# A change to a kernel

A Trainium2 kernel in raw Bass. Each change is traced through the code before it is run; then its result is given, and at the end why.

## The inputs

From the reference program:

~~~python
kernel_name = 'mk_adaln_ffn_d2_seqx_r8_9e7c70'
~~~

The reference program's inputs, by name, type and shape:

~~~text
x: float32 [32, 32, 256]
itok_B_1_198: int32 [32]
itok_B_0_7: int32 [32]
L0_cond_weights: float32 [200, 32, 32]
L0_ffn_ln1_w: float32 [256]
L0_ffn_ln2_w: float32 [256]
L0_ffn_wq: float32 [256, 2048]
L0_ffn_wk: float32 [256, 512]
L0_ffn_wv: float32 [256, 512]
L0_ffn_wo: float32 [2048, 256]
L0_ffn_qnorm_w: float32 [2048]
L0_ffn_knorm_w: float32 [512]
L0_ffn_router_w: float32 [256, 8]
L0_ffn_router_bias: float32 [8]
L0_ffn_wg: float32 [8, 256, 128]
L0_ffn_wu: float32 [8, 256, 128]
L0_ffn_wd: float32 [8, 128, 256]
L1_cond_weights: float32 [8, 32, 32]
L1_ffn_gate_w: float32 [16, 256]
L1_ffn_gate_b: float32 [16]
L1_ffn_w1_shared: float32 [256, 176]
L1_ffn_w2_shared: float32 [176, 256]
L1_ffn_w3_shared: float32 [256, 176]
L1_ffn_w1_routed: float32 [16, 256, 176]
L1_ffn_w2_routed: float32 [16, 176, 256]
L1_ffn_w3_routed: float32 [16, 256, 176]
~~~

## The kernel

This version passes the check below. Parts that the changes do not touch are left out, as marked.

~~~python
import concourse.bass as bass
from concourse import mybir
from contextlib import ExitStack
F32 = mybir.dt.float32
F32R = mybir.dt.float32r
BF16 = mybir.dt.bfloat16
I32 = mybir.dt.int32
U32 = mybir.dt.uint32
ALU = mybir.AluOpType
ACT = mybir.ActivationFunctionType
AX = mybir.AxisListType
P = 128
BANK = 512
def adaln_moe_program(nc, x, idx01, cw0, lnw12, wq, wk, wv, wo, qn_w, kn_w,
# ... lines 15 to 17 left out
                      c_iotar, c_iotab, c_steps, c_hi, out):
    B, C, D = x.shape
    BT = P // C
    T = B // BT
    NT = B * C
    KD = D // P
# ... lines 24 to 29 left out
    E1 = gate_wT.shape[1]
    HID = w1r.shape[2]
    HC = HID // 2
    NH = NT // BANK
    EPS = 1e-6
    SCALE = float(DH) ** -0.5
    QK = H + KV
    NPIECE = (H + 2 * KV) * DH // BANK
    NWO = H * D // 1024
    TOPK0, TOPK1 = 2, 4
    NONE = -3.25e38
    TK = T * TOPK1
    NB = (NT * TOPK1 + E1 * (P - 1)) // P
    NBT = -(-NB // T) * T
# ... lines 44 to 51 stand in the diff
            return ctx.enter_context(nc.sbuf_tensor(name, shape, dt))
        def sem(name):
            return top.enter_context(nc.semaphore(name))
        bank = [top.enter_context(nc.psum_tensor(f"bank{i}", [P, BANK], F32)) for i in range(4)]
        qbanks = top.enter_context(nc.psum_tensor("qbanks", [P, 4, BANK], F32))
        xin = sb("xin", [P, T, D])
        x1 = sb("x1", [P, T + 1, D])
        wbd1 = sb("wbd1", [P, T, P])
        ident = sb("ident", [P, P])
# ... lines 61 to 63 left out
        gbias = sb("gbias", [P, E1])
# ... lines 65 to 70 left out
        gw = sb("gw", [P, KD, E1])
# ... lines 72 to 75 left out
        junkx = sb("junkx", [P, D], BF16)
        padrow = sb("padrow", [P, NBT])
# ... lines 78 to 80 left out
        iotab = sb("iotab", [P, NBT], BF16)
        steps = sb("steps", [P, T])
        hi = sb("hi", [P, TK], BF16)
# ... lines 84 to 89 left out
        wo_h = sb("wo_h", [P, H, D], F32R, ph1)
        raw = ExitStack()
        wo_raw = sb("wo_raw", [P, H, D], F32, raw)
        raw.close()
        wo_l = sb("wo_l", [P, H, D], F32R, ph1)
# ... lines 95 to 101 left out
        hn = sb("hn", [P, D], F32, ph1)
# ... lines 103 to 121 left out
        ph2 = ExitStack()
# ... lines 123 to 125 left out
        wd_s = sb("wd_s", [P, E0, D], F32, dense)
        wA_h = [sb(f"wA_h{i}", [P, KD, P], F32R, dense) for i in range(2)]
        wA_l = [sb(f"wA_l{i}", [P, KD, P], F32R, dense) for i in range(2)]
        wB_h = [sb(f"wB_h{i}", [P, KD, P], F32R, dense) for i in range(2)]
        wB_l = [sb(f"wB_l{i}", [P, KD, P], F32R, dense) for i in range(2)]
        wC_h = [sb(f"wC_h{i}", [P, D], F32R, dense) for i in range(2)]
        wC_l = [sb(f"wC_l{i}", [P, D], F32R, dense) for i in range(2)]
        sel0 = sb("sel0", [P, E0, P], BF16, dense)
        combT = sb("combT", [P, NT], BF16, dense)
        comb3 = sb("comb3", [P, T, 3 * E0], BF16, dense)
        dense.close()
# ... lines 137 to 143 stand in the diff
        prod1 = [sb(f"prod1_{i}", [P, HID], F32, sparse) for i in range(2)]
        act1 = [sb(f"act1_{i}", [P, HID], F32, sparse) for i in range(2)]
        aT = [sb(f"aT{i}", [P, 2, P], F32, sparse) for i in range(2)]
        bhot = sb("bhot", [P, TK, NBT], BF16, sparse)
        bt3 = sb("bt3", [P, NBT, E1], F32, sparse)
        sparse.close()
        under_w2 = sb("under_w2", [P, 2 * NPIECE * KD * BANK], F32, ph2)
        w2_s = sb("w2_s", [P, 2, E1, D], F32, ph2)
        dense = ExitStack()
        outT = sb("outT", [P, KD, NT], F32, dense)
        hn2 = outT[:, :, :].rearrange("p k n -> p (k n)").rearrange("p (t d) -> p t d", d=D)
        featT_h = sb("featT_h", [P, KD, NT], F32R, dense)
        featT_l = sb("featT_l", [P, KD, NT], F32R, dense)
        dense.close()
# ... lines 158 to 168 stand in the diff
        ws2 = sb("ws2", [P, 2, D], F32, ph2)
        EM = max(E0, E1)
        sig = sb("sig", [P, T * EM], F32, ph2)
        score = sb("score", [P, T * EM], F32, ph2)
        top8 = sb("top8", [P, T, 8], F32, ph2)
        rest = sb("rest", [P, T * EM], F32, ph2)
        total = sb("total", [P, T], F32, ph2)
        comb = sb("comb", [P, T * EM], F32, ph2)
        gate_s = sb("gate_s", [P, BANK], F32, ph2)
        prod = sb("prod", [P, BANK], F32, ph2)
        act = sb("act", [P, 2, BANK], F32, ph2)
        dense = ExitStack()
        sigT = sb("sigT", [E0, NT], F32, dense)
        dense.close()
        act_h = sb("act_h", [P, 4, BANK], F32R, ph2)
# ... lines 184 to 186 left out
        mp = sb("mp", [P, T, E1], F32, ph2)
        gt = sb("gt", [P, E1, T], F32, ph2)
        maskb = sb("maskb", [P, (T + 1) * E1], BF16, ph2)
        topp = sb("topp", [P, T, 8], F32, ph2)
        nblk = sb("nblk", [P, E1], F32, ph2)
        cend = sb("cend", [P, E1], F32, ph2)
        cst = sb("cst", [P, E1], F32, ph2)
        unit = sb("unit", [P, E1], F32, ph2)
        posi = sb("posi", [P, TK], I32, ph2)
        bi = sb("bi", [P, TK], I32, ph2)
# ... lines 197 to 203 stand in the diff
        gidx = sb("gidx", [P, NBT], I32, ph2)
        btab = sb("btab", [P, NBT], I32, ph2)
        ph2.close()
        s_x = [sem("x_tile0_loaded"), sem("x_rest_loaded")]
        s_idx = sem("idx_loaded")
        s_cst = sem("ident_lnw_loaded")
        s_tab = [sem("table_parts_k_loaded"), sem("table_parts_q_loaded")]
        s_msk = sem("mask_loaded")
        s_cst2 = sem("router_loaded")
# ... lines 213 to 218 left out
        s_zero = sem("wbd0_and_pads_zeroed")
# ... lines 220 to 300 left out
        s_feat = sem("feature_rows_stored")
# ... lines 302 to 308 left out
        s_xg = [sem(f"block_rows_gathered{j}") for j in range(RING)]
        s_xT = sem("block_transposed")
        s_xc = sem("block_copied")
        s_gu = sem("block_first_products")
        s_h1 = sem("block_h1_taken")
        s_prod = sem("block_h1_h2")
        s_act1 = sem("block_act_ready")
        s_aT = sem("block_act_transposed")
        s_ac = sem("block_act_copied")
# ... lines 318 to 324 stand in the diff
        s_saT = sem("shared_act_transposed")
        s_sac = sem("shared_act_copied")
        s_sD = sem("shared_down_done")
        s_sy = sem("shared_rows_ready")
        s_fin = sem("out_rows_ready")
        s_out = sem("out_stored")
        block = top.enter_context(nc.Block())
        qv = qbanks[:, :, :].rearrange("p b n -> p (b n)")
        bT, bK, bV, bP = bank[0], bank[1], bank[2], bank[3]
        X0, X1, X2, X3 = bank
        tr_bank = [X0, X1, X0, qbanks[:, 3, :], X0]
        o_bank = [X0, X1, X2, qbanks[:, 0, :]]
        end_bank = [X0, X1, X2, X3]
# ... lines 338 to 343 left out
        def back_bank(t):
            return back_banks[t % 3][:, 0:D]
        bank_pair = [X0, X1]
        down_bank = [X2, X3]
        def chunk_weights(c):
            return (wg_s[:, bass.ds(c, 1), :, :].rearrange("p a k n -> p (a k) n"),
                    wu_s[:, bass.ds(c, 1), :, :].rearrange("p a k n -> p (a k) n"),
                    wd_s[:, bass.ds(c, 1), :].rearrange("p a n -> p (a n)"))
        @block.sync
        def _(sp):
            sp.dma_start(idx[:], idx01).then_inc(s_idx, 16)
            sp.dma_start(xin[:, 0, :], x_v[:, 0, :]).then_inc(s_x[0], 16)
            def load_piece(n):
                if n < NPIECE:
                    src = [wk, wv][n] if n < 2 else wq[:, (n - 2) * BANK:(n - 1) * BANK]
                    sp.dma_start(wqkv[:, n, :, :], src.rearrange("(k p) n -> p k n", p=P)).then_inc(s_wst[n], 16)
# ... lines 360 to 363 left out
            def row_to_all(v):
                return v.rearrange("(a n) -> a n", a=1).broadcast_to([P, v.shape[0]])
# ... lines 366 to 385 left out
            for src, dst in ((c_padrow, padrow), (c_steps, steps)):
                sp.dma_start(dst[:], src).then_inc(s_cst3, 16)
            for src, dst in ((c_ltri, ltri), (c_ones, ones), (c_iotar, iotar), (c_iotab, iotab), (c_hi, hi)):
                sp.dma_start(dst[:], src.bitcast(BF16)).then_inc(s_cst3, 16)
            sp.wait_ge(s_q, 4 * T)
            half = E0 // 2
            for lo, s in ((0, s_w0[0]), (half, s_w0[1])):
                e = slice(lo, lo + half)
                sp.dma_start(wg_s[:, e], wg[e].rearrange("e (k p) i -> p e k i", p=P)).then_inc(s, 16)
# ... lines 395 to 400 stand in the diff
                sp.dma_start(w13[:, k, :, 0:HID], w1r[:, r, :].rearrange("e p c -> p e c")).then_inc(s_w1, 16)
                sp.dma_start(w13[:, k, :, HID:], w3r[:, r, :].rearrange("e p c -> p e c")).then_inc(s_w1, 16)
                sp.dma_start(w2_s[0:HC, k, :, :], w2r[:, c, :].rearrange("e c d -> c e d")).then_inc(s_w1, 16)
            sp.dma_start(ws13[:, :, 0:HID], w1s.rearrange("(k p) c -> p k c", p=P)).then_inc(s_w1, 16)
            sp.dma_start(ws13[:, :, HID:], w3s.rearrange("(k p) c -> p k c", p=P)).then_inc(s_w1, 16)
# ... lines 406 to 417 stand in the diff
            sp.wait_ge(s_out, 16 * T)
        @block.tensor
        def _(pe):
            def passes(dst, lh, ll, rh, rl, start, stop):
                pe.matmul(dst, lh, rh, start=start, stop=False)
                pe.matmul(dst, lh, rl, start=False, stop=False)
                return pe.matmul(dst, ll, rh, start=False, stop=stop)
            def cond0(lo, hi):
                for t in range(lo, hi):
                    if t >= 4:
                        pe.wait_ge(s_res, t - 3)
                    pe.matmul(qbanks[:, t % 4, 0:D], wbd0[:, t, :], xin[:, t, :],
# ... lines 430 to 445 left out
            def scores(g):
                if g == 0:
                    pe.matmul(X1[:], identb[:], mask[:], start=True, stop=False)
                for a in range(BT):
                    u = (g * BT + a) * C
                    last = pe.matmul(X1[:, u:u + C], qT[:, a, g, :, :].rearrange("p r c -> p (r c)"), kT[:, g, a, :],
# ... lines 452 to 454 left out
            def probs_T():
                for g in range(KV):
                    last = pe.transpose(X1[:, g * P:(g + 1) * P],
# ... lines 458 to 467 left out
            def output(lo, hi, par):
                for h in range(lo, hi):
                    last = passes(X3[:, 0:D], oT_h[par][:, h, :, :].rearrange("p a c -> p (a c)"),
# ... lines 471 to 594 left out
            def features1(t):
# ... lines 596 to 600 left out
                pe.matmul(qbanks[:, 2 + t % 2, 0:D], wbd1[:, t, :], x1[:, t, :], start=True, stop=True)
                for k in range(KD):
                    last = pe.matmul(b[:, k, :], x1[:, t, k * P:(k + 1) * P], wbd1[:, t, :], start=True, stop=True)
                last.then_inc(s_fT[1], 1)
            def logits1(t):
                pe.wait_ge(s_fc, t + 1)
                for k in range(KD):
                    last = pe.matmul(X2[:, t * E1:(t + 1) * E1], ft[:, t, k, :], gw[:, k, :],
# ... lines 609 to 630 left out
            def mixture():
# ... lines 632 to 641 left out
                def gate(q, n, first):
                    if n % 2 == 0:
                        pe.wait_ge(s_wsl, 2 * q + n // 2 + 1)
                    if not (first and n == 0):
                        pe.wait_ge(s_fst, 4 * q + n)
                    half_product(bT, wA_h[n // 2], wA_l[n // 2], n % 2).then_inc(s_G, 1)
                def up(q, n, first):
                    if not (first and n == 0):
# ... lines 650 to 657 left out
                def weights(q, n, first):
                    if not (first and n < 2):
                        pe.wait_ge(s_act, 4 * q + n - 1)
                    r = slice(n % 2 * BANK, (n % 2 + 1) * BANK)
                    pe.matmul([bV, bP][n % 2][:], sel0[:, bass.ds(2 * q + n // 2, 1), :].rearrange("p a n -> p (a n)"),
# ... lines 663 to 704 left out
            def ranks():
                r = X0[:, 0:(T + 1) * E1]
                pe.wait_ge(s_mask, 1)
                pe.matmul(r, ltri[:], maskb[:], start=True, stop=False)
                for n in range(1, T + 1):
                    last = pe.matmul(r[:, n * E1:], ones[:], maskb[:, 0:(T + 1 - n) * E1], start=False, stop=n == T)
                last.then_inc(s_rank, 1)
            def slots(half):
                pe.wait_ge(s_hot, half + 1)
                for i in range(half * TK // 2, (half + 1) * TK // 2):
                    last = pe.matmul(X1[:, 0:2 * NBT], rhot[:, i, :], mov[:, i, :, :].rearrange("p a n -> p (a n)"),
                                     start=i == 0, stop=i == TK - 1)
                if half:
                    last.then_inc(s_slot, 1)
            def block_T(i):
                pe.wait_ge(s_xg[i % RING], 16 * (i // RING + 1))
                for k in range(KD):
                    last = pe.transpose(qbanks[:, i % 2, k * P:(k + 1) * P], xg[i % RING][:, k * P:(k + 1) * P], ident[:])
                last.then_inc(s_xT, 1)
            def block_expert(i):
                return pe.value_load(btab[0:1, i:i + 1], min_val=0, max_val=E1 - 1)
            def block_first(i, e):
                pe.wait_ge(s_xc, i + 1)
                for k in range(KD):
                    last = pe.matmul(qbanks[:, 2 + i % 2, 0:2 * HID], xT[i % 2][:, k, :],
                                     w13[:, k, bass.ds(e, 1), :].rearrange("p a n -> p (a n)"),
# ... lines 731 to 738 left out
            def block_down(i, e):
                pe.wait_ge(s_ac, i + 1)
                if i >= 2:
                    pe.wait_ge(s_y, i - 1)
                for k in range(2):
                    last = pe.matmul(down_bank[i % 2][:, 0:D], aT[i % 2][0:HC, k, :],
                                     w2_s[0:HC, k, bass.ds(e, 1), :].rearrange("p a n -> p (a n)"),
# ... lines 746 to 777 left out
            def shared_down(t):
# ... lines 779 to 781 left out
                for k in range(2):
                    last = pe.matmul(X3[:, 0:D], aT[t % 2][0:HC, k, :], ws2[0:HC, k, :], start=k == 0, stop=k == 1)
# ... lines 784 to 823 left out
        def _(act_e):
# ... lines 825 to 832 left out
            def squares0(lo, hi):
                for t in range(lo, hi):
# ... lines 835 to 837 left out
                    nc.scalar.activation(junkx[:], x1[:, t, :], ACT.Square,
                                         accum_out=ssq[:, t:t + 1]).then_inc(s_ssq, 1)
# ... lines 840 to 854 left out
            def q_squares(t, n, mid):
# ... lines 856 to 858 left out
                nc.scalar.activation(junk[:, n, :], qbanks[:, n, :], ACT.Square,
                                     accum_out=qkss[:, n:n + 1]).then_inc(s_qss, 1)
            def kv(t, par, mid):
# ... lines 862 to 864 left out
                nc.scalar.activation(junk[:, 4, :], X2[:], ACT.Square, accum_out=qkss[:, 4:5]).then_inc(s_kss, 1)
# ... lines 866 to 874 left out
            def step(t, par, q=True, mid=True, wo=True, t0=False, end=False):
# ... lines 876 to 899 left out
                def probs_copy():
                    act_e.wait_ge(s_pT, t)
                    nc.scalar.activation(pT[:, :, :].rearrange("p g n -> p (g n)"), X1[:], ACT.Copy).then_inc(s_pTc, 1)
# ... lines 903 to 919 left out
                if wo:
                    act_e.wait_ge(s_x1, t - 1)
                    act_e.wait_ge(s_ssq, t + T - 2)
                    u = bass.ds(t - 2, 1)
                    nc.scalar.activation(junkx[:], x1[:, u, :].rearrange("p a d -> p (a d)"),
                                         ACT.Square, accum_out=ssq[:, u]).then_inc(s_ssq, 1)
# ... lines 926 to 958 left out
            def run_mixture():
# ... lines 960 to 970 left out
                def pair(q, first, second, more):
                    for n in range(4):
                        s = 4 * q + n
                        if first and n == 0:
                            sigmoid(1)
                        act_e.wait_ge(s_G, s + 1)
                        if not (first and n == 0):
                            act_e.wait_ge(s_prd, s)
                        nc.scalar.activation(gate_s[:], bT[:], ACT.Silu).then_inc(s_fst, 1)
                        if first and n == 1:
                            comb_copy()
                        if n:
                            high(q, n - 1, not first)
                        elif not first:
                            high(q - 1, 3, not second)
                        if n == 0:
                            split_ab(2 * q + 1, 1, not first)
                        if n == 1:
                            split_c(2 * q, 0, not first)
                        if n == 2 and more:
                            split_ab(2 * q + 2, 0, True)
                        if n == 3:
                            split_c(2 * q + 1, 1, not first)
# ... lines 994 to 1008 left out
            def slot_rows():
                act_e.wait_ge(s_slot, 1)
                nc.scalar.activation(hi128[:], X1[:, NBT:2 * NBT], ACT.Copy, scale=float(P)).then_inc(s_hi, 1)
# ... lines 1012 to 1015 left out
            def experts():
                def group(i, n=RING, more=RING):
# ... lines 1018 to 1027 left out
                with act_e.Fori(1, NB // RING) as q:
                    group(RING * q)
                lo = NB // RING * RING
# ... lines 1031 to 1041 left out
            def shared_rows(t):
                act_e.wait_ge(s_sD, t + 1)
                nc.scalar.activation(xin[:, t, :], X3[:, 0:D], ACT.Copy).then_inc(s_sy, 1)
# ... lines 1045 to 1052 left out
            nc.scalar.activation(junkx[:], x1[:, T - 1, :], ACT.Square,
                                 accum_out=ssq[:, T - 1:T]).then_inc(s_ssq, 1)
# ... lines 1055 to 1059 left out
            nc.scalar.activation(sig[:, 0:T * E1], X2[:, 0:T * E1], ACT.Sigmoid).then_inc(s_sig[1], 1)
# ... lines 1061 to 1071 left out
        def _(pool):
            nc.gpsimd.memset(mhalf[:], -0.5).then_inc(s_zero, 1)
            nc.gpsimd.memset(wbd0[:], 0.0).then_inc(s_zero, 1)
            nc.gpsimd.memset(x1[:, T, :], 0.0).then_inc(s_zero, 1)
            nc.gpsimd.memset(rms[:, T:T + 1], 0.0).then_inc(s_zero, 1)
            def gather(m, t, s):
                nc.gpsimd.indirect_dma_start(
                    crows[:, m, t, :], None, [cw0, cw1][m].rearrange("s c d -> (s c) d"),
                    bass.IndirectOffsetOnAxis(ap=cidx[:, m, t:t + 1].bitcast(U32), axis=0),
# ... lines 1081 to 1090 left out
            def split_ab(c, j):
                pool.wait_ge(s_wsh, c + 1)
                wa_s, wb_s, _ = chunk_weights(c)
                nc.gpsimd.tensor_tensor(wA_l[j][:], wa_s, wA_h[j][:].bitcast(F32), ALU.subtract)
                nc.gpsimd.tensor_tensor(wB_l[j][:], wb_s, wB_h[j][:].bitcast(F32),
                                        ALU.subtract).then_inc(s_wsl, 1)
# ... lines 1097 to 1099 left out
            def sum_rows(lo, hi):
                pool.wait_ge(s_x1, hi)
                for t in range(lo, hi):
                    nc.gpsimd.tensor_tensor(xin[:, t, :], xin[:, t, :], x1[:, t, :], ALU.add).then_inc(s_xs, 1)
            def step(t, par, q=True, mid=True, k=True, end=False):
                if q and k:
# ... lines 1106 to 1108 left out
                    nc.gpsimd.tensor_tensor(qk[:, H:QK, 0:2 * HALF], qk[:, H:QK, 0:2 * HALF], rot[:, H:QK, :],
                                            ALU.add).then_inc(s_krot, 1)
# ... lines 1111 to 1115 left out
                if q:
                    for i in range(2):
                        r = slice(i * H // 2, (i + 1) * H // 2)
                        pool.wait_ge(s_qpost, 2 * t + i + 1)
                        nc.gpsimd.tensor_tensor(qk[:, r, 0:2 * HALF], qk[:, r, 0:2 * HALF], rot[:, r, :],
                                                ALU.add).then_inc(s_qrot, 1)
# ... lines 1122 to 1124 left out
            nc.gpsimd.tensor_tensor(qk[:, H:QK, 0:2 * HALF], qk[:, H:QK, 0:2 * HALF], rot[:, H:QK, :],
                                    ALU.add).then_inc(s_krot, 1)
# ... lines 1127 to 1143 left out
            def run_mixture():
                q_all = E0 // 2
                def split_c(c, j):
                    pool.wait_ge(s_wch, c + 1)
                    nc.gpsimd.tensor_tensor(wC_l[j][:], chunk_weights(c)[2], wC_h[j][:].bitcast(F32),
                                            ALU.subtract).then_inc(s_wcl, 1)
                def low(q, n):
                    pool.wait_ge(s_ah, 4 * q + n + 1)
                    nc.gpsimd.tensor_tensor(act_l[:, n, :], act[:, n % 2, :], act_h[:, n, :].bitcast(F32),
                                            ALU.subtract).then_inc(s_al, 1)
                def pair(q, first, more):
                    if not first:
# ... lines 1156 to 1160 left out
                    if more:
                        split_ab(2 * q + 2, 0)
                    low(q, 2)
                    split_c(2 * q + 1, 1)
                pair(0, True, True)
                with pool.Fori(1, q_all - 1) as q:
                    pair(q, False, True)
                pair(q_all - 1, False, False)
                low(q_all - 1, 3)
# ... lines 1170 to 1188 stand in the diff
                    if i + RING + 3 < NB:
                        block_gather(i + RING + 3)
                    block_scatter(i)
            run_mixture()
            for t in range(T):
                pool.wait_ge(s_sh, t + 1)
                nc.gpsimd.tensor_tensor(act1[t % 2][:], h1[t % 2][:], prod1[t % 2][:], ALU.mult).then_inc(s_sact, 1)
            experts()
        @block.vector
        def _(dve):
            chain = [0]
            def then(ins):
                chain[0] += 1
                ins.then_inc(s_dve, 1)
                dve.wait_ge(s_dve, chain[0])
            V = nc.vector
            dve.wait_ge(s_idx, 16 * 2)
            V.tensor_scalar(cidx[:], idx[:], float(C), rowno[:, 0:1], ALU.mult, ALU.add).then_inc(s_cidx, 1)
            def piece_low(n):
                dve.wait_ge(s_wh, n + 1)
                if n < NPIECE:
                    V.tensor_tensor(wqkv_l[:, n, :, :], wqkv[:, n, :, :], wqkv_h[:, n, :, :].bitcast(F32),
                                    ALU.subtract).then_inc(s_wl, 1)
                else:
                    r = slice(4 * (n - NPIECE), 4 * (n - NPIECE) + 4)
                    V.tensor_tensor(wo_l[:, r, :], wo_raw[:, r, :], wo_h[:, r, :].bitcast(F32),
                                    ALU.subtract).then_inc(s_wl, 1)
# ... lines 1216 to 1219 left out
            def rows0(lo, hi):
                for t in range(lo, hi):
                    dve.wait_ge(s_c0, t + 1)
                    V.tensor_copy(x1[:, t, :], qbanks[:, t % 4, 0:D]).then_inc(s_res, 1)
            dve.wait_ge(s_zero, 4)
# ... lines 1225 to 1229 left out
            V.tensor_scalar(rms[:, 0:1], ssq[:, 0:1], 1.0 / D, EPS, ALU.mult, ALU.add).then_inc(s_ms, 1)
            dve.wait_ge(s_rms, 1)
            V.tensor_scalar(hn[:], x1[:, 0, :], rms[:, 0:1], None, ALU.mult).then_inc(s_hn, 1)
            piece_low(1)
            def tables(h0, h1):
                for lo_d, hi_d in ((0, HALF), (HALF, 0)):
                    last = V.tensor_tensor(wb[:, h0:h1, lo_d:lo_d + HALF], wa[:, h0:h1, hi_d:hi_d + HALF],
                                           sinT[:, lo_d:lo_d + HALF].unsqueeze(1).broadcast_to([P, h1 - h0, HALF]),
                                           ALU.mult)
                then(last)
                then(V.tensor_tensor(wa[:, h0:h1, 0:2 * HALF], wa[:, h0:h1, 0:2 * HALF],
                                     cosT[:, :].unsqueeze(1).broadcast_to([P, h1 - h0, 2 * HALF]), ALU.mult))
            def straight(r, src, h0, h1):
                V.scalar_tensor_tensor(qk[:, h0:h1, :].rearrange("p h d -> p (h d)"), src, r,
                                       wa[:, h0:h1, :].rearrange("p h d -> p (h d)"), ALU.mult, ALU.mult)
            def swapped(r, src, h0, h1):
                sv = src.rearrange("p (h d) -> p h d", d=DH)
                for lo, hi in ((0, HALF), (HALF, 0)):
                    last = V.scalar_tensor_tensor(rot[:, h0:h1, lo:lo + HALF], sv[:, :, hi:hi + HALF], r,
                                                  wb[:, h0:h1, lo:lo + HALF], ALU.mult, ALU.mult)
# ... lines 1250 to 1254 left out
            def rows_low(t):
                dve.wait_ge(s_hTh, t + 1)
                for k in range(KD):
                    last = V.scalar_tensor_tensor(hT_l[:, k, :], X2[:, k * P:(k + 1) * P], lnw[:, 0, k:k + 1],
                                                  hT_h[:, k, :].bitcast(F32), ALU.mult, ALU.subtract)
                last.then_inc(s_hTl, 1)
            def mean_squares(lo, hi):
                dve.wait_ge(s_ssq, T + hi)
                V.tensor_scalar(rms[:, lo:hi], ssq[:, lo:hi], 1.0 / D, EPS, ALU.mult, ALU.add).then_inc(s_ms, 1)
            def scaled_rows(lo, hi):
                dve.wait_ge(s_rms, 3 + max(0, lo - (T - 3)))
                for t in range(lo, hi):
                    V.tensor_scalar(hn2[:, t, :], x1[:, t, :], rms[:, t:t + 1], None, ALU.mult).then_inc(s_hn2, 1)
            def features_low(t):
# ... lines 1269 to 1271 left out
                for k in range(KD):
                    last = V.scalar_tensor_tensor(featT_l[:, k, r], b[:, k, :], lnw[:, 1, k:k + 1],
                                                  featT_h[:, k, r].bitcast(F32), ALU.mult, ALU.subtract)
                last.then_inc(s_fTl, 1)
            def step(t, par, q=True, mid=True, wo=True, t0=False, end=False):
                if q:
                    dve.wait_ge(s_kss, t + 1)
                    V.tensor_scalar(qkr[:, 1:2], qkss[:, 4:5], 1.0 / (KV * DH), EPS, ALU.mult, ALU.add).then_inc(s_kms, 1)
# ... lines 1280 to 1293 left out
                if t0:
# ... lines 1295 to 1301 left out
                    V.tensor_scalar(rms[:, 1:T], ssq[:, 1:T], 1.0 / D, EPS, ALU.mult, ALU.add).then_inc(s_ms, 1)
                    piece_low(4)
                    dve.wait_ge(s_rms, 2)
                if q:
                    dve.wait_ge(s_hT, t + 1)
                    u = bass.ds(t + 1, 1)
                    V.tensor_scalar(hn[:], x1[:, u, :].rearrange("p a d -> p (a d)"), rms[:, u], None,
                                    ALU.mult).then_inc(s_hn, 1)
# ... lines 1310 to 1315 left out
                if mid:
                    dve.wait_ge(s_sc, t)
                    scores = X1[:, :].rearrange("p (u c) -> p u c", c=C)
                    V.tensor_reduce(smax[:], scores, AX.X, ALU.max).then_inc(s_mx, 1)
                    dve.wait_ge(s_mx, t)
                    V.tensor_tensor(sm[:], scores, smax[:].unsqueeze(2).broadcast_to([P, KV * BT, C]),
                                    ALU.subtract).then_inc(s_sub, 1)
# ... lines 1323 to 1325 left out
                    V.tensor_reduce(psm[:], prob[:], AX.X, ALU.add).then_inc(s_sum2, 1)
# ... lines 1327 to 1329 left out
                    V.tensor_tensor(prob[:], prob[:], psm[:].unsqueeze(2).broadcast_to([P, KV * BT, C]),
                                    ALU.mult).then_inc(s_p, 1)
# ... lines 1332 to 1336 left out
                if q:
                    dve.wait_ge(s_qss, 4 * t + 4)
                    V.tensor_reduce(qkr[:, 2:3], qkss[:, 0:4], AX.X, ALU.add).then_inc(s_qsum, 1)
                    dve.wait_ge(s_qsum, t + 1)
                    V.tensor_scalar(qkr[:, 0:1], qkr[:, 2:3], 1.0 / (H * DH), EPS, ALU.mult, ALU.add).then_inc(s_qms, 1)
# ... lines 1342 to 1346 left out
                def second_residual():
                    dve.wait_ge(s_wo, t - 1)
                    u = x1[:, bass.ds(t - 2, 1), :].rearrange("p a d -> p (a d)")
                    V.tensor_tensor(u, u, X3[:, 0:D], ALU.add).then_inc(s_x1, 1)
# ... lines 1351 to 1355 left out
                if mid:
                    for a in range(BT):
# ... lines 1358 to 1361 left out
                        V.tensor_tensor(oT_l[1 - par][:, :, a, :], b[:, :].rearrange("p (h c) -> p h c", c=C),
                                        oT_h[1 - par][:, :, a, :].bitcast(F32), ALU.subtract).then_inc(s_ol, 1)
# ... lines 1364 to 1380 left out
            V.tensor_tensor(rw_l[:], rw[:], rw_h[:].bitcast(F32), ALU.subtract).then_inc(s_rwl, 1)
            step(T, 0, q=False, end=True)
            def first_product():
                dve.wait_ge(s_fst, 1)
                dve.wait_ge(s_U, 1)
                V.tensor_tensor(prod[:], gate_s[:], bK[:], ALU.mult).then_inc(s_prd, 1)
            def per_expert(z, E):
                return z[:, 0:T * E].rearrange("p (t e) -> p t e", e=E)
            def choose(E, K, bias, src):
                then(V.tensor_tensor(per_expert(score, E), per_expert(src, E),
                                     bias[:].unsqueeze(1).broadcast_to([P, T, E]), ALU.add))
                for t in range(T):
                    last = V.max(top8[:, t, :], score[:, t * E:(t + 1) * E])
                then(last)
                then(V.memset(top8[:, :, K:8], NONE))
                for t in range(T):
# ... lines 1397 to 1408 stand in the diff
                V.tensor_copy(per_expert(sig, E0), per_expert(bV, E0))
                choose(E0, TOPK0, rbias, bV)
                first_product()
                combine(E0, sig)
                then(V.tensor_copy(comb3[:, :, 0:E0], c))
                then(V.tensor_tensor(c, c, comb3[:, :, 0:E0], ALU.subtract))
                then(V.tensor_copy(comb3[:, :, E0:2 * E0], c))
                V.tensor_tensor(comb3[:, :, 2 * E0:3 * E0], c, comb3[:, :, E0:2 * E0], ALU.subtract).then_inc(s_cb3, 1)
# ... lines 1417 to 1419 left out
            def run_mixture():
                q_all = E0 // 2
                def pair(q, first):
                    for n in range(4):
                        s = 4 * q + n
                        if not (first and n == 0):
# ... lines 1426 to 1428 left out
                            V.tensor_tensor(prod[:], gate_s[:], bK[:], ALU.mult).then_inc(s_prd, 1)
                        dve.wait_ge(s_BC, s + 1)
                        dve.wait_ge(s_prd, s + 1)
                        if not (first and n < 2):
                            dve.wait_ge(s_al, s - 1)
                        V.tensor_tensor(act[:, n % 2, :], prod[:], [bV, bP][n % 2][:], ALU.mult).then_inc(s_act, 1)
                pair(0, True)
                with dve.Fori(1, q_all) as q:
                    pair(q, False)
                for i in range(2):
                    dve.wait_ge(s_D, 4 * q_all - 1 + i)
                    V.tensor_copy(outT[:, 1, i * BANK:(i + 1) * BANK], qbanks[:, 2 + i, :]).then_inc(s_mx0[i], 1)
            def router1():
                E, K, n = E1, TOPK1, NBT
                V.memset(maskb[:, T * E:(T + 1) * E], 0.0)
                V.memset(unit[:], 1.0)
# ... lines 1445 to 1451 stand in the diff
                                     steps[:].unsqueeze(1).broadcast_to([P, E, T]), ALU.is_gt))
                then(V.tensor_reduce(nblk[:], gt[:], AX.X, ALU.add))
                then(V.tensor_tensor_scan(cend[:], unit[:], nblk[:], 0.0, ALU.mult, ALU.add))
                then(V.tensor_tensor(cst[:], cend[:], nblk[:], ALU.subtract))
                then(V.scalar_tensor_tensor(mp[:], cst[:].unsqueeze(1).broadcast_to([P, T, E]), float(P),
                                            rank[:, 0:T, :], ALU.mult, ALU.add))
                then(V.scalar_tensor_tensor(mp[:], mp[:], 1.0, maskb[:, 0:T * E].rearrange("p (t e) -> p t e", e=E),
                                            ALU.add, ALU.mult))
                for t in range(T):
                    last = V.max(topp[:, t, :], mp[:, t, :])
                then(last)
                then(V.tensor_scalar(posi[:].rearrange("p (t k) -> p t k", k=K), topp[:, :, 0:K], -1.0, None, ALU.add))
                V.tensor_scalar(bi[:], posi[:], 7, None, ALU.logical_shift_right)
                then(V.tensor_scalar(ri[:], posi[:], P - 1, None, ALU.bitwise_and))
                V.tensor_copy(bf[:], bi[:])
                then(V.tensor_copy(rf[:], ri[:]))
                N = TK // 2
                for h in range(2):
                    a = slice(h * N, (h + 1) * N)
                    then(V.tensor_tensor(bhot[:, a, :], bf[:, a].unsqueeze(2).broadcast_to([P, N, n]),
                                         iotab[:].unsqueeze(1).broadcast_to([P, N, n]), ALU.is_equal))
                    V.tensor_scalar(mov[:, a, 0, :], bhot[:, a, :], padrow[:, 0:1], None, ALU.mult)
                    V.tensor_tensor(mov[:, a, 1, :], bhot[:, a, :], hi[:, a].unsqueeze(2).broadcast_to([P, N, n]), ALU.mult)
                    V.tensor_tensor(rhot[:, a, :], rf[:, a].unsqueeze(2).broadcast_to([P, N, P]),
                                    iotar[:].unsqueeze(1).broadcast_to([P, N, P]), ALU.is_equal).then_inc(s_hot, 1)
                then(V.tensor_tensor(bt3[:], cend[:].unsqueeze(1).broadcast_to([P, n, E]),
                                     iotab[:].unsqueeze(2).broadcast_to([P, n, E]), ALU.is_le))
                then(V.tensor_reduce(bsum[:], bt3[:], AX.X, ALU.add))
                V.tensor_scalar(btab[:], bsum[:], float(E - 1), None, ALU.min).then_inc(s_btab, 1)
# ... lines 1481 to 1507 stand in the diff
                        if not (first and j < 2):
# ... lines 1509 to 1514 stand in the diff
                    group(RING * q)
                lo = NB // RING * RING
                group(lo, NB - lo)
                rows_out(NB - 2, (NB - 2) % RING, 16 * ((NB - 2) // RING))
                act_copy(NB - 1, (NB - 1) % 2)
                rows_out(NB - 1, (NB - 1) % RING, 16 * ((NB - 1) // RING))
            mean_squares(T - 2, T - 1)
            scaled_rows(T - 2, T - 1)
# ... lines 1523 to 1525 left out
            V.tensor_tensor(x1[:, T - 1, :], x1[:, T - 1, :], X3[:, 0:D], ALU.add).then_inc(s_x1, 1)
# ... lines 1527 to 1532 left out
            def second_rows(t):
                dve.wait_ge(s_bk, t + 1)
                V.tensor_tensor(x1[:, t, :], xin[:, t, :], back_bank(t), ALU.add).then_inc(s_x2, 1)
            def rows_copy(t):
                dve.wait_ge(s_fT[1], t + 1)
                V.tensor_copy(rows[:, t, :], qbanks[:, 2 + t % 2, 0:D]).then_inc(s_rows, 1)
            second_rows(0)
            second_rows(1)
            for t in range(T):
                if t + 2 < T:
                    second_rows(t + 2)
                rows_copy(t)
            dve.wait_ge(s_cst3, 16 * 7)
            router1()
            for t in range(T):
                dve.wait_ge(s_sy, t + 1)
# ... lines 1549 to 1562 stand in the diff
        "L1_ffn_gate_b", "L1_ffn_w1_shared", "L1_ffn_w2_shared", "L1_ffn_w3_shared", "L1_ffn_w1_routed",
        "L1_ffn_w2_routed", "L1_ffn_w3_routed"]
def shape_constants():
    import numpy as np
    one = 0x3F80
    p = np.arange(128)
    pos = (p % 32).astype(np.float32)
    inv = (1.0 / np.float32(1000000.0) ** (np.arange(0, 64, 2, dtype=np.float32) / np.float32(64))).astype(np.float32)
    ang = pos[:, None] * inv[None, :]
    cos, sin = np.cos(ang), np.sin(ang)
    mask = np.tile(np.where(np.arange(32)[None, :] <= pos[:, None], 0, 0xFF62).astype(np.uint16), (1, 16))
    sel0 = np.zeros((128, 8, 128), np.uint16)
    for e in range(8):
        sel0[[e, 8 + e, 16 + e], e, :] = one
    def bits(a):
        return (np.ascontiguousarray(a, dtype=np.float32).view(np.uint32) >> 16).astype(np.uint16)
    return {"c_ident": np.eye(128, dtype=np.float32), "c_identb": np.eye(128, dtype=np.uint16) * np.uint16(one),
            "c_mask": mask, "c_cos": np.concatenate([cos, cos], 1).astype(np.float32),
            "c_sin": np.concatenate([-sin, sin], 1).astype(np.float32), "c_rowno": pos[:, None],
            "c_sel0": sel0,
            "c_padrow": (p[:, None] + 128 * np.arange(48)[None, :]).astype(np.float32),
            "c_ltri": np.triu(np.ones((128, 128), np.uint16), 1) * np.uint16(one),
            "c_ones": np.full((128, 128), one, np.uint16),
# ... lines 1586 to 1592 stand in the diff
    from concourse import mybir as _mybir
    from concourse.bass_utils import run_bass_kernel_spmd as _run
    nc = _bacc.Bacc("TRN2", target_bir_lowering=False, num_devices=1)
    arrays, args = {}, []
    laid = dict(inputs)
    laid["indices"] = _np.stack([_np.repeat(inputs[name].reshape(8, 4).T, 32, axis=0)
                                 for name in ("itok_B_1_198", "itok_B_0_7")], axis=1)
    laid["ln_w"] = _np.stack([inputs[name].reshape(2, 128).T for name in ("L0_ffn_ln1_w", "L0_ffn_ln2_w")], axis=1)
    laid["L1_ffn_gate_w"] = inputs["L1_ffn_gate_w"].T
# ... lines 1602 to 1605 left out
    for name, a in arrays.items():
        args.append(nc.dram_tensor(name, a.shape, _mybir.dt.from_np(a.dtype), kind="ExternalInput").ap())
    args.append(nc.dram_tensor("out_rows", arrays["in_x"].shape, F32, kind="ExternalOutput").ap())
# ... lines 1609 to 1611 left out
~~~

## The check

Each version is built for the chip and then run in the instruction-level simulator with its race detector on. The run must end, and the outputs must be finite and agree with the reference within bounds. A version can fail by a data race, a semaphore race, a deadlock, NaN or inf, wrong values, a read of memory that it has not written, or a refusal by the build. The simulator fills memory that was never written with NaN and refuses most reads of bytes that still belong to an earlier tile.

## Change 1, to the kernel above

~~~diff
--- before.py
+++ after.py
@@ -44,8 +44,9 @@
     RING = 4
     x_v = x.rearrange("(t a) c d -> (a c) t d", a=BT)
     out_v = out.rearrange("(t a) c d -> (a c) t d", a=BT)
-    feat = nc.dram_tensor("feature_rows", [NT, D], F32)
-    yrows = nc.dram_tensor("expert_rows", [NBT * P + TOPK1 * NT, D], F32)
+    feat = nc.dram_tensor("feature_rows", [NT, D + E1], F32)
+    PADS = -(-(NBT * P + NT) // NT) * NT
+    yrows = nc.dram_tensor("expert_sums", [PADS + 2 * NT, D], F32)
     top = ExitStack()
     with top:
         def sb(name, shape, dt=F32, ctx=top):
@@ -137,7 +138,7 @@
         sparse = ExitStack()
         rows = sb("rows", [P, T, D], F32, sparse)
         ft = sb("ft", [P, T, KD, P], F32, sparse)
-        xg = [sb(f"xg{i}", [P, D], F32, sparse) for i in range(RING)]
+        xg = [sb(f"xg{i}", [P, D + E1], F32, sparse) for i in range(RING)]
         yb = [sb(f"yb{i}", [P, D], F32, sparse) for i in range(RING)]
         xT = [sb(f"xT{i}", [P, KD, P], F32, sparse) for i in range(2)]
         h1 = [sb(f"h1_{i}", [P, HID], F32, sparse) for i in range(2)]
@@ -158,11 +159,11 @@
         sparse = ExitStack()
         mov = sb("mov", [P, TK, 2, NBT], BF16, sparse)
         rhot = sb("rhot", [P, TK, P], BF16, sparse)
-        eqw = sb("eqw", [P, T, TOPK1, E1], F32, sparse)
+        ehot = sb("ehot", [P, NBT, E1], F32, sparse)
         sparse.close()
         under_w13 = sb("under_w13", [P, 3 * KD * NT], F32, ph2)
         sparse = ExitStack()
-        back1 = sb("back1", [P, T, TOPK1, D], F32, sparse)
+        back1 = sb("back1", [P, T, 2, D], F32, sparse)
         sparse.close()
         w13 = sb("w13", [P, KD, E1, 2 * HID], F32, ph2)
         ws13 = sb("ws13", [P, KD, 2 * HID], F32, ph2)
@@ -197,7 +198,8 @@
         ri = sb("ri", [P, TK], I32, ph2)
         bf = sb("bf", [P, TK], BF16, ph2)
         rf = sb("rf", [P, TK], BF16, ph2)
-        wts = sb("wts", [P, TK], F32, ph2)
+        sw = [sb(f"sw{i}", [P, 1], F32, ph2) for i in range(RING)]
+        wjunk = [sb(f"wjunk{i}", [P, E1], F32, ph2) for i in range(RING)]
         bsum = sb("bsum", [P, NBT], F32, ph2)
         hi128 = sb("hi128", [P, NBT], F32, ph2)
         sidx = sb("sidx", [P, NBT], I32, ph2)
@@ -318,7 +320,10 @@
         s_dn = sem("block_down_done")
         s_y = sem("block_rows_ready")
         s_put = [sem(f"block_rows_scattered{j}") for j in range(RING)]
-        s_back = [sem(f"expert_rows_back{t}") for t in range(T)]
+        s_back = [sem(f"expert_sums_back{t}") for t in range(T // 2)]
+        s_zacc = sem("expert_sums_zeroed")
+        s_sw = sem("block_weights_ready")
+        s_cw = sem("expert_weights_ready")
         s_sgu = sem("shared_first_products")
         s_sh = sem("shared_halves_taken")
         s_sact = sem("shared_act_ready")
@@ -395,6 +400,9 @@
                 sp.dma_start(wu_s[:, e], wu[e].rearrange("e (k p) i -> p e k i", p=P)).then_inc(s, 16)
                 sp.dma_start(wd_s[:, e], wd[e].rearrange("e i d -> i e d")).then_inc(s, 16)
             sp.wait_ge(s_x1, T)
+            sp.wait_ge(s_zero, 4)
+            sp.dma_start(yrows[PADS:, :].rearrange("(a p) d -> p a d", p=P),
+                         x1[:, T, :].unsqueeze(1).broadcast_to([P, 2 * T, D])).then_inc(s_zacc, 16)
             sp.dma_start(sel0[:], c_sel0.bitcast(BF16)).then_inc(s_sel, 16)
             for k in range(KD):
                 r, c = slice(k * P, (k + 1) * P), slice(k * HC, (k + 1) * HC)
@@ -406,12 +414,16 @@
             sp.dma_start(ws2[0:HC, :, :], w2s.rearrange("(j c) d -> c j d", j=2)).then_inc(s_w1, 16)
             for t in range(T):
                 sp.wait_ge(s_rows, t + 1)
-                sp.dma_start(feat[t * P:(t + 1) * P, :], rows[:, t, :]).then_inc(s_feat, 16)
+                sp.dma_start(feat[t * P:(t + 1) * P, 0:D], rows[:, t, :]).then_inc(s_feat, 16)
+            sp.wait_ge(s_cw, 1)
+            sp.dma_start(feat[:, D:].rearrange("(t p) e -> p t e", p=P),
+                         comb[:, 0:T * E1].rearrange("p (t e) -> p t e", e=E1)).then_inc(s_feat, 16)
             for j in range(RING):
                 sp.wait_ge(s_put[j], 16 * ((NB + RING - 1 - j) // RING))
-            back_v = yrows[NBT * P:, :].rearrange("(k t p) d -> t p k d", k=TOPK1, t=T)
-            for t in range(T):
-                sp.dma_start(back1[:, t, :, :], back_v[t]).then_inc(s_back[t], 16)
+            back_v = yrows[PADS:, :].rearrange("(k t p) d -> p t k d", k=2, t=T)
+            for t in range(T // 2):
+                for k in range(2):
+                    sp.dma_start(back1[:, 2 * t:2 * t + 2, k, :], back_v[:, 2 * t:2 * t + 2, k, :]).then_inc(s_back[t], 16)
             for t in range(T):
                 sp.wait_ge(s_fin, t + 1)
                 sp.dma_start(out_v[:, t, :], x1[:, t, :]).then_inc(s_out, 16)
@@ -1170,19 +1182,23 @@
             def block_gather(i):
                 if i >= RING:
                     pool.wait_ge(s_xT, i - RING + 1)
+                    pool.wait_ge(s_sw, i - RING + 1)
                 nc.gpsimd.indirect_dma_start(
                     xg[i % RING][:], None, feat[:, :],
                     bass.IndirectOffsetOnAxis(ap=gidx[:, i:i + 1].bitcast(U32), axis=0),
                 ).then_inc(s_xg[i % RING], 16)
             def block_scatter(i):
                 pool.wait_ge(s_y, i + 1)
+                if i >= 2:
+                    pool.wait_ge(s_put[(i - 2) % RING], 16 * ((i - 2) // RING + 1))
                 nc.gpsimd.indirect_dma_start(
                     yrows[:, :], bass.IndirectOffsetOnAxis(ap=sidx[:, i:i + 1].bitcast(U32), axis=0),
-                    yb[i % RING][:], None,
+                    yb[i % RING][:], None, compute_op=ALU.add,
                 ).then_inc(s_put[i % RING], 16)
             def experts():
                 pool.wait_ge(s_gidx, 1)
-                pool.wait_ge(s_feat, 16 * T)
+                pool.wait_ge(s_feat, 16 * (T + 1))
+                pool.wait_ge(s_zacc, 16)
                 for i in range(RING + 3):
                     block_gather(i)
                 for i in range(NB):
@@ -1397,12 +1413,16 @@
                     e = slice(t * E, (t + 1) * E)
                     last = V.match_replace(rest[:, e], top8[:, t, :], score[:, e], NONE)
                 then(last)
-            def combine(E, src):
+            def combine(E, src, done=None):
                 c = per_expert(comb, E)
                 then(V.scalar_tensor_tensor(c, per_expert(rest, E), NONE, per_expert(src, E), ALU.is_equal, ALU.mult))
                 then(V.tensor_reduce(total[:], c, AX.X, ALU.add))
                 then(V.reciprocal(total[:], total[:]))
-                then(V.tensor_tensor(c, c, total[:].unsqueeze(2).broadcast_to([P, T, E]), ALU.mult))
+                last = V.tensor_tensor(c, c, total[:].unsqueeze(2).broadcast_to([P, T, E]), ALU.mult)
+                if done is None:
+                    then(last)
+                else:
+                    last.then_inc(done, 1)
             def router0():
                 c = per_expert(comb, E0)
                 dve.wait_ge(s_sgT, 1)
@@ -1445,7 +1465,7 @@
                 dve.wait_ge(s_sig[1], 1)
                 choose(E, K, gbias, sig)
                 V.tensor_scalar(maskb[:, 0:T * E], rest[:, 0:T * E], NONE, None, ALU.is_equal).then_inc(s_mask, 1)
-                combine(E, score)
+                combine(E, score, s_cw)
                 dve.wait_ge(s_rank, 1)
                 rank = X0[:, 0:(T + 1) * E].rearrange("p (t e) -> p t e", e=E)
                 then(V.tensor_tensor(gt[:], rank[:, T, :].unsqueeze(2).broadcast_to([P, E, T]),
@@ -1481,27 +1501,37 @@
                 dve.wait_ge(s_slot, 1)
                 dve.wait_ge(s_hi, 1)
                 then(V.tensor_tensor(hi128[:], hi128[:], padrow[:], ALU.max))
-                then(V.tensor_tensor(sidx[:], hi128[:], X1[:, 0:n], ALU.add))
+                def parity(z, o):
+                    return z.rearrange("p (b o) -> p o b", o=2)[:, o, :]
+                V.tensor_tensor(parity(sidx[:], 0), parity(hi128[:], 0), parity(X1[:, 0:n], 0), ALU.add)
+                then(V.scalar_tensor_tensor(parity(sidx[:], 1), parity(hi128[:], 1), float(NT), parity(X1[:, 0:n], 1),
+                                            ALU.add, ALU.add))
                 V.tensor_scalar(gidx[:], sidx[:], NT - 1, None, ALU.bitwise_and).then_inc(s_gidx, 1)
-                for k in range(K):
-                    last = V.tensor_tensor(eqw[:, :, k, :], mp[:], topp[:, :, k:k + 1].broadcast_to([P, T, E]), ALU.is_equal)
-                then(last)
-                for k in range(K):
-                    last = V.tensor_tensor(eqw[:, :, k, :], eqw[:, :, k, :], per_expert(comb, E), ALU.mult)
-                then(last)
-                then(V.tensor_reduce(wts[:], eqw[:].rearrange("p t k e -> p (t k) e"), AX.X, ALU.add))
+                then(V.tensor_tensor(ehot[:], cst[:].unsqueeze(1).broadcast_to([P, n, E]),
+                                     iotab[:].unsqueeze(2).broadcast_to([P, n, E]), ALU.is_le))
+                then(V.tensor_tensor(ehot[:], ehot[:], bt3[:], ALU.subtract))
             def experts():
                 def rows_out(i, j, k):
                     dve.wait_ge(s_dn, i + 1)
                     if k is not None:
                         dve.wait_ge(s_put[j], k)
-                    V.tensor_copy(yb[j][:], down_bank[j % 2][:, 0:D]).then_inc(s_y, 1)
+                    dve.wait_ge(s_sw, i + 1)
+                    V.tensor_scalar(yb[j][:], down_bank[j % 2][:, 0:D], sw[j][:], None, ALU.mult).then_inc(s_y, 1)
+                def block_weights(i, j, k, last_y):
+                    dve.wait_ge(s_xg[j], k)
+                    if last_y is not None:
+                        dve.wait_ge(s_y, last_y)
+                    V.scalar_tensor_tensor(wjunk[j][:], xg[j][:, D:], 1.0, ehot[:, bass.ds(i, 1), :].rearrange("p a e -> p (a e)"),
+                                           ALU.mult, ALU.mult, accum_out=sw[j][:]).then_inc(s_sw, 1)
                 def act_copy(i, j):
                     dve.wait_ge(s_aT, i + 1)
                     V.tensor_copy(aT[j][0:HC, :, :].rearrange("p k n -> p (k n)"),
                                   bank_pair[j][0:HC, 0:2 * P]).then_inc(s_ac, 1)
                 def group(i, n=RING, first=False):
                     for j in range(n):
+                        if n == RING or j < n - 1:
+                            block_weights(i + j + 1, (j + 1) % RING, 4 * i + 16 + 16 * (j == RING - 1),
+                                          None if first and j < RING - 1 else i + j - 2)
                         dve.wait_ge(s_h1, i + j + 1)
                         V.tensor_tensor(prod1[j % 2][:], h1[j % 2][:], qbanks[:, 2 + j % 2, HID:2 * HID],
                                         ALU.mult).then_inc(s_prod, 1)
@@ -1509,6 +1539,7 @@
                             rows_out(i + j - 2, (j - 2) % RING, None if first else 4 * i - 16 * (j < 2))
                         if not (first and j == 0):
                             act_copy(i + j - 1, (j - 1) % 2)
+                block_weights(0, 0, 16, None)
                 group(0, first=True)
                 group(RING)
                 with dve.Fori(2, NB // RING) as q:
@@ -1549,14 +1580,9 @@
                 V.tensor_tensor(x1[:, t, :], x1[:, t, :], xin[:, t, :], ALU.add)
             experts()
             for t in range(T):
-                dve.wait_ge(s_back[t], 16)
-                for k in range(TOPK1):
-                    r = V.scalar_tensor_tensor(x1[:, t, :], back1[:, t, k, :], wts[:, t * TOPK1 + k:t * TOPK1 + k + 1],
-                                               x1[:, t, :], ALU.mult, ALU.add)
-                    if k < TOPK1 - 1:
-                        then(r)
-                    else:
-                        r.then_inc(s_fin, 1)
+                dve.wait_ge(s_back[t // 2], 16 * 2)
+                then(V.tensor_tensor(x1[:, t, :], x1[:, t, :], back1[:, t, 0, :], ALU.add))
+                V.tensor_tensor(x1[:, t, :], x1[:, t, :], back1[:, t, 1, :], ALU.add).then_inc(s_fin, 1)
 _INS = ["x", "indices", "L0_cond_weights", "ln_w", "L0_ffn_wq",
         "L0_ffn_wk", "L0_ffn_wv", "L0_ffn_wo", "L0_ffn_qnorm_w", "L0_ffn_knorm_w", "L0_ffn_router_w",
         "L0_ffn_router_bias", "L0_ffn_wg", "L0_ffn_wu", "L0_ffn_wd", "L1_cond_weights", "L1_ffn_gate_w",
@@ -1586,7 +1612,7 @@
             "c_iotar": bits(np.tile(np.arange(128), (128, 1))),
             "c_iotab": bits(np.tile(np.arange(48), (128, 1))),
             "c_steps": np.tile(128 * np.arange(8, dtype=np.float32), (128, 1)),
-            "c_hi": bits(np.tile((48 + 8 * np.arange(4)[None, :] + np.arange(8)[:, None]).reshape(1, -1), (128, 1)))}
+            "c_hi": bits(np.tile((56 + 0 * np.arange(4)[None, :] + np.arange(8)[:, None]).reshape(1, -1), (128, 1)))}
 def kernel(**inputs):
     import numpy as _np
     import concourse.bacc as _bacc
~~~

### Trace

1. Hunks in order.
- `feat` widens to `D + E1` columns. `PADS` is added, and `yrows` becomes `[PADS + 2 * NT, D]`.
- `xg` widens by `E1`.
- `eqw` is replaced by `ehot`, and `back1` shrinks to two planes.
- `wts` is replaced by four `sw` and four `wjunk`.
- `s_back` becomes T/2 semaphores; `s_zacc`, `s_sw` and `s_cw` are new.
- SP zeroes `yrows[PADS:]` from `x1[:, T, :]`.
- SP stores features in columns 0:D and `comb` in columns D:, and loads two planes back.
- Pool: gathers also wait `s_sw`; scatters accumulate and wait for scatter i-2.
- `combine` gains `done`; router1 passes `s_cw`.
- `sidx` is split by block parity; `ehot` is formed.
- `rows_out` scales by `sw[j]`; `block_weights` is new.
- The final sum becomes two adds; `c_hi` becomes 56 + t.

2. Sizes. `ident` and the constants fit D=256, T=8, NT=1024. With E1=16, NB = (4096 + 16*127)//128 = 47 and NBT = 48, which agrees with the 48-wide constants. `PADS` = ceil(7168/1024)*1024 = 7168, and `yrows` has 9216 rows.

3. Slot arithmetic. A real slot has `hi128` = 128*(56+t) and `X1[:, 0:n]` = p, so the row is 7168 + token. Odd blocks add 1024, so the largest row is 9215, in bounds. 7168 is 7*1024, so `bitwise_and` with `NT - 1` returns the token. 56 to 63 are exact in bf16. An empty slot takes `padrow`, p + 128b: even blocks keep it, odd blocks reach p + 128(b+8). These never coincide, because b+8 stays odd, and all lie under 7168. Each `tensor_tensor` here has one PSUM input. The index arithmetic holds.

4. Can two accumulates meet on one row? A block belongs to one expert, so its tokens are distinct. Blocks i and i-1 use different halves. Block i waits `s_put[(i - 2) % RING]` at 16*((i-2)//4+1): i=2 waits `s_put[0]`≥16, i=6 waits `s_put[0]`≥32, i=46 waits `s_put[0]`≥192 (block 44, the twelfth). The Trainium skill's DMA page warns that accumulates on the same bytes must wait for the earlier semaphore; this wait supplies that. Earlier same-parity scatters follow by the chain.

5. Zeroing. SP waits `s_zero`≥4, after Pool's memset of `x1[:, T, :]`; the view has 16 row groups of 128, matching `2 * T`. A repeated source is allowed. Pool waits `s_zacc`≥16 before experts. The rows zeroed are 7168 to 9215 only.

6. Who writes rows 0 to 7167 before the first scatter? The printed writers of `yrows` are the zero DMA, `yrows[PADS:, :]`, and the scatter. The scatter was formerly a plain write; with `compute_op=ALU.add` the destination is read first, as the DMA page says of accumulating transfers. Of 47*128 = 6016 slots, 4096 are real, leaving 1920 empty ones, each with a pad row. Are empty slots skipped? Nothing masks them: `padrow` gives each a valid row. Does a zero weight help? `ehot` is 0 only past the last used block, and zero added to an unwritten value still reads it. So 1920 pad rows are read unwritten. The result stays there: `back_v` starts at `PADS`, so no output depends on them.

7. `block_weights` by hand. The preamble handles block 0 at `s_xg[0]`≥16. Group 0: j=0,1,2 handle blocks 1,2,3 at 16; j=3 handles block 4 at 32 with `s_y`≥1, and `rows_out(0)` ran at j=2. Group 4, j=0: block 5, 4*4+16=32, `s_y`≥2, given by `rows_out(1)` one trip before. Group 44 with n=3: blocks 45 and 46 at 192, the twelfth fill. Total `s_sw` is 47. `sw[j]` is thus rewritten only after its reader, and `s_sw`≥i+1 precedes `rows_out`'s scalar read.

8. Deadlock? Gather 7 stands before scatter 0 and needs `s_sw`≥4: block 3's weights run at j=2 of group 0, needing only gather 3. Gather 8 needs `s_sw`≥5: block 4 needs `s_y`≥1, from DVE itself, and gather 4. In general gather m needs weights m-4, while DVE at weights m-4 wants only gathers up to m-4. No cycle appears.

9. `xg` overwriting: the gather now waits both `s_xT` and `s_sw` at i-3, covering PE's read and DVE's read of the extra columns.

10. Weights. `ehot` is (cst≤b) minus (cend≤b), a one-hot of the block's expert. `bt3` and `ehot` are chained by `then`. `comb` is stored after `s_cw`, and Pool waits `s_feat`≥144, eight feature stores plus one. Intermediate steps of `combine` keep `then`. The `accum_out` form of `scalar_tensor_tensor` is not described in the Trainium skill beyond accumulator outputs existing.

11. Overlays. `mov` 6144 + `rhot` 8192 + `ehot` 3072 = 17408 bytes, under `under_w13`'s 24576. `ehot` now reaches 1024 bytes into `featT_l`, whose mixture readers finished before the `s_bk` results DVE has consumed. The `xg` growth is 256 bytes in its overlay. `back1` halves. The standing tensors grow by some 150 bytes of declared size; the full total cannot be formed.

12. Tail. `s_back[t // 2]` gets two DMAs and DVE waits 32, the full count. The first add is chained, the second raises `s_fin`. SP's `s_put` totals are 192 for j=0..2 and 176 for j=3, matching 47 blocks.

13. Weighing. Semaphores, slots and values trace clean. The one fault is step 6: on every schedule the accumulating scatter reads pad rows that nothing wrote, where the simulator holds NaN. Since the sums never reach the output, it might go unnoticed if such destination reads in DRAM are not tested; the check nevertheless lists a read of unwritten memory as a failure. The forecast is that this read is met first, with a sizeable chance that the version passes.

Verdict before the run: it reads memory that it has not written, or goes out of bounds (chance of passing: 45 in 100).

### Result

The version passed the check. It also gave the right result on a Trainium2 chip.

## Why change 1 passed

A near version failed with a data race:

~~~text
RaceCondition: Single-core race (core 0)
WRITE(sw0) without proper synchronization with prior op READ(sw0) which is DVE instruction #446, but this WRITE is only synchronized with DVE instructions through #443.
Prior Instruction I-5624 : DVE TensorScalarPtr wait:S[block_weights_ready]>=1 out=[dt.float32@yb0_set:[[256, 128], [1, 256]]] in=[dt.float32@bank2_set:[[512, 128], [1, 256]], dt.float32@sw0_set:[[1, 128], [1, 1]]] op0=AluOpType.mult reverse0=False op1=AluOpType.bypass reverse1=False apply_transpose=False is_tensor_scalar_addr=False is_scalar_tensor_tensor=False is_tensor_tensor_scan=False negate_second_output=False  update:S[block_rows_ready]++1
[cut]
~~~

From that version to this one:

~~~diff
--- before.py
+++ after.py
@@ -1518,6 +1518,8 @@
                     dve.wait_ge(s_sw, i + 1)
                     V.tensor_scalar(yb[j][:], down_bank[j % 2][:, 0:D], sw[j][:], None, ALU.mult).then_inc(s_y, 1)
-                def block_weights(i, j, k):
+                def block_weights(i, j, k, last_y):
                     dve.wait_ge(s_xg[j], k)
+                    if last_y is not None:
+                        dve.wait_ge(s_y, last_y)
                     V.scalar_tensor_tensor(wjunk[j][:], xg[j][:, D:], 1.0, ehot[:, bass.ds(i, 1), :].rearrange("p a e -> p (a e)"),
                                            ALU.mult, ALU.mult, accum_out=sw[j][:]).then_inc(s_sw, 1)
@@ -1529,5 +1531,6 @@
                     for j in range(n):
                         if n == RING or j < n - 1:
-                            block_weights(i + j + 1, (j + 1) % RING, 4 * i + 16 + 16 * (j == RING - 1))
+                            block_weights(i + j + 1, (j + 1) % RING, 4 * i + 16 + 16 * (j == RING - 1),
+                                          None if first and j < RING - 1 else i + j - 2)
                         dve.wait_ge(s_h1, i + j + 1)
                         V.tensor_tensor(prod1[j % 2][:], h1[j % 2][:], qbanks[:, 2 + j % 2, HID:2 * HID],
@@ -1537,5 +1540,5 @@
                         if not (first and j == 0):
                             act_copy(i + j - 1, (j - 1) % 2)
-                block_weights(0, 0, 16)
+                block_weights(0, 0, 16, None)
                 group(0, first=True)
                 group(RING)
~~~

The weak place is the reuse of `sw[j]`. Four slots serve 47 blocks, and `rows_out` reads `sw[j]` three steps after its weights are formed and one step before the slot is rewritten.

In group 0 at j=3, `block_weights(i + j + 1, ...)` rewrites slot 0 for block 4, after `rows_out(0)` at j=2. The added `dve.wait_ge(s_y, last_y)` holds it until `s_y` is 1, the increment attached to `rows_out(0)`. In general block m waits for `s_y` ≥ m-3, the count after `rows_out(m-4)`, the last reader of that slot.

The near version lacked this wait. Its message names a write of `sw0` against I-5624, the multiply by `sw0` that updates `block_rows_ready` (`s_y`). That is DVE instruction #446, while the write was synchronized only through #443. Both accesses are on DVE, so queue order did not satisfy the checker. The deciding rule comes from the message.

The accumulate order holds by the wait on `s_put[(i - 2) % RING]`, because adjacent blocks write different planes. Pad slots accumulate onto rows under `PADS`, and `back_v` starts at `PADS`, so whatever they hold reaches no output.

The trace in hindsight. Step 6, ranked first by step 13, went wrong. Its facts stand: nothing printed writes rows under `PADS`, and 1920 empty slots still scatter there with `compute_op=ALU.add`. The passing version still has those accumulations.

The unchecked assumption was that the destination read inside an accumulating DMA to DRAM counts as the failing kind of unwritten read. The run shows that it did not here. The Trainium skill says that the accumulate reads its destination, but states nothing on how the check treats that read.

The printed code showed the harmless side already: `back_v = yrows[PADS:, :]` never loads those rows, and `gidx` masks pad indices to valid tokens. Step 6 said so of `back_v`, and step 13 allowed that the read might go unnoticed, yet the verdict still named it as the likelier outcome.

Step 7 found the real risk and closed it correctly; its semaphore values recount. The other counts checked (9215, 17408 bytes, 192 and 176) also hold.

To carry over. When a scratch slot in a ring gains a new reader, check that a wait or an explicit drain orders its next write after that reader, even on the same DVE queue. When a scatter becomes an accumulate, separate rows that reach an output from pad rows that nothing loads.
